# A change to a kernel

A Trainium2 kernel in raw Bass. Each change is traced through the code before it is run; then its result is given, and at the end why.

## The inputs

From the reference program:

~~~python
kernel_name = 'mk_gnn_preln_d1_gnn_r8_8262ed'
_drawn_inputs = setup_inputs
def setup_inputs(seed: int=0):
    np.random.seed(seed)
    _w = jnp.asarray
    def _rec_inputs():
        import jax
        import jax.numpy as jnp
        _gk = jax.random.key(seed)
        x = -0.0002117 + 1 * jax.random.normal(jax.random.fold_in(_gk, 1), (6250, 512), jnp.float32)
        src = jax.random.randint(jax.random.fold_in(_gk, 2), (100000,), 0, 6250, jnp.int32)
        dst = jax.random.randint(jax.random.fold_in(_gk, 3), (100000,), 0, 6250, jnp.int32)
        _o = jnp.argsort(dst, stable=True)
        src = src[_o]
        dst = dst[_o]
        return (x, src, dst)
    x, src, dst = _rec_inputs()
    def _L0_gnn_setup():
        import jax, jax.numpy as jnp
        import numpy as np
        N = 6250
        E = 20000
        D = 512
        H = 512
        NEG_SLOPE = 0.01
        def _cheb_norm(src, dst, n):
            deg = jax.ops.segment_sum(jnp.ones((src.shape[0],), jnp.float32), src, num_segments=n)
            dinv = jnp.where(deg > 0, jax.lax.rsqrt(jnp.maximum(deg, 1.0)), 0.0)
            return -dinv[src] * dinv[dst]
        def _cheb_conv(x, src, dst, norm, W0, W1, b):
            def prop(h):
                return jax.ops.segment_sum(h[src] * norm[:, None], dst, num_segments=x.shape[0])
            out = x @ W0
            tx1 = prop(x)
            out = out + tx1 @ W1
            return out + b
        def _layer_norm(x, gamma, beta, eps=1e-05):
            mu = jnp.mean(x, axis=-1, keepdims=True)
            var = jnp.mean(jnp.square(x - mu), axis=-1, keepdims=True)
            return (x - mu) * jax.lax.rsqrt(var + eps) * gamma + beta
        key = jax.random.key(seed)
        ks = jax.random.split(key, 8)
        s_in = 1.0 / np.sqrt(D)
        s_h = 1.0 / np.sqrt(H)
        x = jax.random.normal(ks[0], (N, D), jnp.float32)
        edge_index = jax.random.randint(ks[1], (2, E), 0, N, dtype=jnp.int64)
        return {'x': x, 'W1_0': jax.random.normal(ks[2], (D, H), jnp.float32) * s_in, 'W1_1': jax.random.normal(ks[3], (D, H), jnp.float32) * s_in, 'b1': jnp.zeros((H,), jnp.float32), 'gamma': jnp.ones((H,), jnp.float32), 'beta': jnp.zeros((H,), jnp.float32), 'W2_0': jax.random.normal(ks[4], (H, H), jnp.float32) * s_h, 'W2_1': jax.random.normal(ks[5], (H, H), jnp.float32) * s_h, 'b2': jnp.zeros((H,), jnp.float32), 'edge_index': edge_index}
    _L0_gnn_all = _L0_gnn_setup()
    _L0_gnn_in = {k: v for k, v in _L0_gnn_all.items() if k in ('W1_0', 'W1_1', 'b1', 'gamma', 'beta', 'W2_0', 'W2_1', 'b2')}
    del _L0_gnn_all
    return {'x': x, 'src': src, 'dst': dst, 'L0_gnn_W1_0': _L0_gnn_in['W1_0'], 'L0_gnn_W1_1': _L0_gnn_in['W1_1'], 'L0_gnn_b1': _L0_gnn_in['b1'], 'L0_gnn_gamma': _L0_gnn_in['gamma'], 'L0_gnn_beta': _L0_gnn_in['beta'], 'L0_gnn_W2_0': _L0_gnn_in['W2_0'], 'L0_gnn_W2_1': _L0_gnn_in['W2_1'], 'L0_gnn_b2': _L0_gnn_in['b2']}
def setup_inputs(seed=0):
    import zlib
    import numpy as np
    out = dict(_drawn_inputs(seed))
    spreads = {'L0_gnn_b1': (0.0, 0.1),
     'L0_gnn_gamma': (1.0, 0.2),
     'L0_gnn_beta': (0.0, 0.1),
     'L0_gnn_b2': (0.0, 0.1)}
    factors = {}
    for name, (base, spread) in spreads.items():
        noise = np.random.default_rng([zlib.crc32(name.encode()), seed]).standard_normal(out[name].shape)
        drawn = base * np.exp(spread * noise) if base else spread * noise
        out[name] = jnp.asarray(drawn.astype(out[name].dtype))
    for name, factor in factors.items():
        out[name] = (out[name] * factor).astype(out[name].dtype)
    return out
~~~

## The kernel

This version passes the check below. Parts that the changes do not touch are left out, as marked.

~~~python
from contextlib import ExitStack
import concourse.bass as bass
from concourse import mybir
F32 = mybir.dt.float32
F32R = mybir.dt.float32r
I32 = mybir.dt.int32
U32 = mybir.dt.uint32
BF16 = mybir.dt.bfloat16
ALU = mybir.AluOpType
ACT = mybir.ActivationFunctionType
AX_X = mybir.AxisListType.X
P = 128
EPS = 1e-5
SLOPE = 0.01
class Count:
    def __init__(self, sem, base=0):
        self.sem, self.base, self.n = sem, base, 0
    def add(self, instruction):
        instruction.then_inc(self.sem, 1)
        self.n += 1
    def settle(self, engine):
        engine.wait_ge(self.sem, self.base + self.n)
def gnn_kernel(nc, x, src, dst, W10, W11, b1, gamma, beta, W20, W21, b2, out):
    N, D = x.shape
    E = src.shape[0]
    KC = D // P
    TR = 125
    NT = N // TR
    TA = 112
    ACT_ROWS = 48
    XG = (0, 2) + tuple(range(5, NT + 1, 5))
    NG = len(XG) - 1
    DVE_TILES = (4, 9, 14, 19, 24, 29, 34, 39, 44, 49)
    DVE_AT = (2, 4, 7, 9, 11, 14, 16, 18, 21, 23)
    TURN_AT = 18
    RW = D + 2
    EP = 125
    EC = E // EP
    HC = 32
    HT = EC // HC
    SLOTS = 15
    SHORT = SLOTS - 1
    GROUP = SHORT + 3 * SLOTS
    S = -(-E // P)
    REST = E - (S - 1) * P
    FB = S // P
    NC = 53
    K = NC - 1
    BASE_MAX = N - P
    NEAR = N - 2 * P
    STATIC = 120
    SPLIT = (0, 1, 4, 6, 7, 9, 10, 12, 13, 14)
    NS = len(SPLIT)
    FULL = tuple(c for c in range(SLOTS) if c not in SPLIT)
    NB = 3
    NH = 9
    NSC = 6
    HD = D // 2
    GW = 5
    TILE_SHIFT = 22
    TILE_MUL = -(-2**TILE_SHIFT // NT)
# ... lines 62 to 68 left out
    table = [nc.dram_tensor(f"table{n}", [N, w], F32, kind="Internal").ap() for n, w in enumerate((RW, D))]
    node_scales = nc.dram_tensor("node_scales", [N, NSC], F32, kind="Internal").ap()
    ctx = ExitStack()
    with ctx:
        def sb(name, shape, dt=F32):
            return ctx.enter_context(nc.sbuf_tensor(name, shape, dt))
        def sem(name):
            return ctx.enter_context(nc.semaphore(name))
        at_rooms = 2 * SLOTS * RW
        ROOMS = 2 * KC + 4 + 2 + 2 + 3
        arena = sb("arena", [P, max(at_rooms + ROOMS * D + RW, NT * RW)])
        node_rows = arena[0:TR, 0:NT * RW].rearrange("p (t n) -> p t n", n=RW)
        nodes = node_rows[:, :, 0:D]
        def room(first, count):
            return arena[:, at_rooms + first * D:at_rooms + (first + count) * D].rearrange("p (c n) -> p c n", n=D)
        rows = [arena[:, u * SLOTS * RW:(u + 1) * SLOTS * RW].rearrange("p (c n) -> p c n", n=RW) for u in range(2)]
        weights_2 = [room(k * KC, KC) for k in range(2)]
# ... lines 86 to 97 left out
        weights_1 = [w_all[:, k * KC * D:(k + 1) * KC * D].rearrange("p (k n) -> p k n", n=D) for k in range(2)]
        weights = [weights_1, weights_2]
        ident = sb("ident", [P, P])
        iota_f = sb("iota_f", [P, P])
# ... lines 102 to 157 left out
        hi_rows_i, hi_rows = iota_i[0:SHORT, :], counts1[0:SHORT, :]
        hi_hots = w_all[0:TR, KC * D:KC * D + SHORT * P]
        hi_i, lo_f = idx_near[:, :], loc_near
        lo_hots = work[:, :, :].rearrange("p a b -> p (a b)")[:, 0:SHORT * NT].rearrange("p (c n) -> p c n", n=NT)
        first_factors = loc_all[:, S:S + SHORT]
        assert SHORT * P <= KC * D and S + SHORT <= (FB + 1) * P
        counts = [iota_i[:, :].bitcast(F32), counts1[:, :]]
        near_rows = [w_all[:, k * D:(k + 1) * D] for k in range(2)]
        iota_pairs = counts1[:, :].bitcast(BF16).rearrange("p (n c) -> p n c", c=2)
        def pair_hots(array):
            return array.bitcast(BF16)[:, 0:SHORT * P].rearrange("p (g n c) -> p g n c", n=P, c=2)
        near_dst = pair_hots(dst_rows[:, :])
        near_src = pair_hots(work[:, 3:5, :].rearrange("p a b -> p (a b)"))
        assert SHORT % 2 == 0 and SHORT * P <= 2 * (FB + 1) * P and SHORT * P <= 4 * D and NEAR == BASE_MAX - P
        ps = [ctx.enter_context(nc.psum_tensor(f"ps{n}", [P, 512], F32)) for n in range(8)]
        tx_ps, tr_ps, mm_ps, high_ps = [ps[0], ps[1]], ps[2], [ps[3], ps[4]], [ps[5], ps[6], ps[7]]
        hist_ps, misc_ps, count_ps = ps[5], ps[6], ps[4]
        src_ps, dst_ps, spread_ps = (ps[0], ps[1]), (ps[3], ps[4]), (ps[2], ps[7])
        s_src, s_dst, s_nxt, s_edges = sem("src_in"), sem("dst_in"), sem("nxt_in"), sem("chunk_edges_in")
        s_dhalf = sem("half_products_done")
        s_nstep, s_nidx, s_nhot = sem("near_steps"), sem("near_indices_ready"), sem("near_hots_ready")
        s_nsum, s_ncount, s_nrows = sem("near_counts_summed"), sem("near_counts_ready"), sem("near_rows_in")
        s_w = [sem(f"w{L}_in") for L in range(2)]
        s_vec = sem("bias_gamma_beta_in")
        s_iota = sem("iota_done")
        s_const = sem("constants_done")
        s_setup = sem("setup_steps")
        s_x = [sem(f"x_in{g}") for g in range(NG)]
        s_sums, s_mean, s_ssq = sem("row_sums_ready"), sem("mean_ready"), sem("row_squares_ready")
        s_ln = sem("vector_norm_steps")
        s_hhot, s_hist = sem("hist_hots_ready"), sem("hist_hots_used")
        s_histend = sem("hist_ready")
        s_post = sem("post_steps")
        s_vdeg, s_sqvdeg = sem("veps_deg_ready"), sem("sqrt_veps_deg_ready")
        s_deg1, s_sqdeg = sem("deg_ready"), sem("sqrt_deg_ready")
        s_factor, s_factor_out = sem("row_factors_ready"), sem("row_factors_out")
        s_scales, s_scal_out = sem("node_scales_ready"), sem("node_scales_out")
        s_ha, s_hd = sem("scalar_h_ready"), sem("vector_h_ready")
        s_viol, s_violsum = sem("viol_ready"), sem("viol_in_psum")
        s_base, s_basesum, s_flag = sem("base_ready"), sem("base_in_psum"), sem("flag_ready")
        s_idx, s_dsts = sem("slot_src_in"), sem("slot_dst_in")
        s_rows, s_dstrows = sem("slot_src_as_floats"), sem("slot_dst_as_floats")
        s_idxps, s_locps = sem("slot_src_turned"), sem("slot_dst_turned")
        s_idxr = sem("idx_ready")
        s_loc, s_loccol = sem("loc_ready"), sem("slot_dst_columns")
        s_first, s_spread, s_hihot = sem("first_factor_steps"), sem("sources_spread"), sem("source_hots_ready")
        s_group, s_fac = sem("factor_groups_in_psum"), sem("first_factors_ready")
        s_tab = sem("table0_out")
        s_gath = [[sem(f"slot_rows_in{u}_{c}") for c in range(SLOTS)] for u in range(2)]
        s_pass, s_dpass, s_apass = sem("pool_passed"), sem("vector_passed"), sem("scalar_passed")
        s_hot, s_full = sem("hot_ready"), sem("full_hot_ready")
        s_hotx, s_carry = sem("next_chunk_hot_ready"), sem("carry_ready")
        s_slot = sem("slot_summed")
        s_tx = sem("tx_in_psum")
        s_txs = sem("txs_ready")
        s_t1, s_txT = sem("txT_in_psum"), sem("txT_ready")
        s_own = [sem(f"own_rows_and_scales_in{u}") for u in range(2)]
        s_own_first = [sem(f"first_own_rows_in{u}") for u in range(2)]
        s_t2, s_ownT = sem("ownT_in_psum"), sem("ownT_ready")
        s_do, s_d1 = sem("own_dense_done"), sem("dense_in_psum")
        s_epi = sem("epilogue_steps")
        s_evar, s_estd = sem("epi_var_ready"), sem("epi_std_ready")
        s_hips, s_high, s_low = sem("high_in_psum"), sem("high_ready"), sem("low_ready")
        s_h1 = sem("h1_ready")
        s_slope, s_hs1 = sem("sloped_ready"), sem("hs1_ready")
        s_tab1 = sem("table1_out")
        s_xr = [sem(f"residual_in{u}") for u in range(2)]
        s_res = sem("residual_added")
        s_fin = sem("out_ready")
        s_out = sem("out_out")
        s_greset = sem("gen_rows_in_reset")
        s_gidx, s_ggath, s_gloc, s_ghot, s_gmm = (sem("gen_idx_copied"), sem("gen_rows_in"),
                                                  sem("gen_loc_ready"), sem("gen_hot_ready"),
                                                  sem("gen_slot_summed"))
        s_gload, s_gtx, s_gtxs, s_gt2, s_gownT = (sem("gen_own_in"), sem("gen_tx_in_psum"), sem("gen_txs_ready"),
                                                  sem("gen_ownT_in_psum"), sem("gen_ownT_ready"))
        s_gt1, s_gtxT, s_gd, s_gepi = (sem("gen_txT_in_psum"), sem("gen_txT_ready"), sem("gen_dense_in_psum"),
                                       sem("gen_epilogue_steps"))
        s_gvar, s_gstd, s_gh1, s_gslope = (sem("gen_var_ready"), sem("gen_std_ready"), sem("gen_h1_ready"),
                                           sem("gen_sloped_ready"))
        s_gfin, s_gout = sem("gen_chunk_ready"), sem("gen_chunk_out")
        block = ctx.enter_context(nc.Block())
        def col(a, t):
            return a[:, bass.ds(t, 1)]
        def slots_of(i):
            return SHORT if i % 4 == 0 and i < NC - 1 else SLOTS
        def first_slot(i):
            return i // 4 * GROUP + (SHORT + (i % 4 - 1) * SLOTS if i % 4 else 0)
        def splits_of(i):
            return tuple(c for c in SPLIT if c < slots_of(i))
        splits_in = [sum(len(splits_of(k)) for k in range(i)) for i in range(NC + 1)]
        split_slots = [(i, c) for i in range(NC) for c in splits_of(i)]
        def split_no(L, i, c):
            return L * splits_in[NC] + splits_in[i] + SPLIT.index(c)
        def slot_no(L, i):
            return L * S + first_slot(i)
        def summed(L, i, c):
            if i < 0:
                L, i = L - 1, i + NC
            return slot_no(L, i) + min(c, slots_of(i) - 1) + 1
        def split_summed(s):
            return summed(s // splits_in[NC], *split_slots[s % splits_in[NC]])
        def full_no(L, i, c):
            return (L * NC + i) * len(FULL) + FULL.index(c)
        def scale(i, n):
            return scal[:, bass.ds(i * NSC + n, 1)]
        def own_in(L, u, h):
            if L:
                return 16 * (2 * ((NC + 1) // 2 if u == 0 else NC // 2) - 1 + h + 1)
            return 16 * (2 * (h + 1) - 1)
        def use_no(L, u, h, c):
            uses = [i for i in range(u, NC, 2) if c < slots_of(i)]
            return L * len(uses) + uses.index(2 * h + u)
        def hotx_of(u):
            n = 2 * NS + u
            return hots[:, n * P:(n + 1) * P]
        def hotx_no(L, i):
            return L * (NC - 2) + i
        def hot_of(u, c):
            if c in SPLIT:
                n = u * NS + SPLIT.index(c)
                return hots[:, n * P:(n + 1) * P]
            n = u * (SLOTS - NS) + FULL.index(c)
            return hots_full[:, n * P:(n + 1) * P]
        def products(i, u):
            if i < NC - 1:
                return [(mm_ps[u][:, :], bass.ds(0, D))]
            return [(mm_ps[u][:, 0:HD], bass.ds(0, HD)), (tx_ps[1 - u][:, 0:HD], bass.ds(HD, HD))]
        def factor_of(i, u, c):
            return rows[u][:, c, D:D + 1] if i else first_factors[:, c:c + 1]
        K_EPI = 5
        def chunks_of(step):
            for i in range(NC):
                step(i, i % 2, i // 2)
        @block.sync
        def _(sp):
# ... lines 294 to 306 left out
                             array[FB * P * P:(S - 1) * P].rearrange("(p c) -> p c", c=P)).then_inc(s, 16)
                sp.dma_start(target[S - 1 - FB * P:S - FB * P, FB * P:FB * P + REST],
                             array[(S - 1) * P:E].rearrange("(p c) -> p c", c=REST)).then_inc(s, 16)
            sp.wait_ge(s_setup, 3)
            for g in range(1, NG):
                if g == 3:
                    slot_rows(src, idx_all, s_idx)
                elif g == 5:
                    slot_rows(dst, dst_rows, s_dsts)
                t0, t1 = XG[g] if g > 1 else 0, XG[g + 1]
                sp.wait_ge(s_ha, sum(t not in DVE_TILES for t in range(t1)))
                if any(t in DVE_TILES for t in range(t1)):
                    sp.wait_ge(s_hd, sum(t in DVE_TILES for t in range(t1)))
                for n0, n1 in parts:
                    sp.dma_start(table_rows[n0:n1, t0:t1, :], node_rows[n0:n1, t0:t1, :]).then_inc(s_tab, 16)
            sp.wait_ge(s_tab, 2 * 16 * (NG - 1))
            sp.wait_ge(s_factor, 1)
            with nc.allow_non_contiguous_dma(reason="the factor in each row of the table"):
                for n0, n1 in ((ACT_ROWS, TA), (TA, TR)):
                    sp.dma_start(table_rows[n0:n1, :, D:RW], factors[n0:n1, :, :]).then_inc(s_factor_out, 16)
            def load_second_weights():
                sp.wait_ge(s_group, 1)
                sp.dma_start(weights[0][1], W11.rearrange("(k p) n -> p k n", p=P)).then_inc(s_w[0], 16)
            def first_node(i):
                return sp.value_load(base_i[0:1, bass.ds(i, 1)], min_val=0, max_val=BASE_MAX)
            def load_own(L, i, u):
                first = first_node(i)
                if L or i >= 2:
                    sp.dma_start(own[u], table[L][bass.ds(first, P), 0:D]).then_inc(s_own[u], 16)
                if L == 0:
                    sp.dma_start(scal[:, bass.ds(i * NSC, NSC)],
                                 node_scales[bass.ds(first, P), :]).then_inc(s_own[u], 16)
            def load_residual(i, u):
                sp.dma_start(xin[u], x[bass.ds(first_node(i), P), :]).then_inc(s_xr[u], 16)
            def store_chunk(array, i, s):
                if i == NC - 1:
                    sp.dma_start(array[BASE_MAX:N, :], stage).then_inc(s, 16)
                else:
                    sp.dma_start(array[bass.ds(first_node(i), P), :], stage).then_inc(s, 16)
            sp.wait_ge(s_base, 1)
            for u in range(2):
                sp.dma_start(own[u], table[0][bass.ds(first_node(u), P), 0:D]).then_inc(s_own_first[u], 16)
            sp.dma_start(weights[0][0], W10.rearrange("(k p) n -> p k n", p=P)).then_inc(s_w[0], 16)
            sp.wait_ge(s_scal_out, 16)
            sp.wait_ge(s_tab, 2 * 16 * (NG - 1))
            def general(L):
                if L == 0:
                    load_second_weights()
                    for target, array in ((bias1, b1), (gam, gamma), (bet, beta), (bias2, b2)):
                        sp.dma_start(target, array.partition_broadcast(P)).then_inc(s_vec, 16)
                    for k, w in enumerate((W20, W21)):
                        sp.dma_start(weights[1][k], w.rearrange("(k p) n -> p k n", p=P)).then_inc(s_w[1], 16)
                    for u in range(2):
                        sp.wait_ge(s_own_first[u], 16)
                with sp.Fori(0, NC) as i:
                    n = L * NC + i
                    sp.wait_ge(s_gout, 16 * (n + 1))
                    first = first_node(i)
                    sp.dma_start(own[0], table[L][bass.ds(first, P), 0:D]).then_inc(s_gload, 16)
                    if L == 0:
                        sp.dma_start(scal[:, bass.ds(i * NSC, NSC)],
                                     node_scales[bass.ds(first, P), :]).then_inc(s_gload, 16)
                    else:
                        sp.dma_start(xin[0], x[bass.ds(first, P), :]).then_inc(s_gload, 16)
                    sp.wait_ge(s_gfin, n + 2)
                    sp.dma_start((out if L else table[1])[bass.ds(first, P), :], stage).then_inc(s_gout, 16)
                sp.wait_ge(s_gout, 16 * ((L + 1) * NC + 1))
            def layer(L):
                if L == 1:
                    sp.wait_ge(s_tab1, 16 * (NC + 1))
                load_own(L, 0, 0)
                load_own(L, 1, 1)
                if L == 0:
                    load_second_weights()
                    for target, array in ((bias1, b1), (gam, gamma), (bet, beta), (bias2, b2)):
                        sp.dma_start(target, array.partition_broadcast(P)).then_inc(s_vec, 16)
                else:
                    load_residual(0, 0)
                    load_residual(1, 1)
                    for k in range(2):
                        sp.dma_start(near_rows[k], table[1][NEAR + k * P:NEAR + (k + 1) * P, :]).then_inc(s_nrows, 16)
                sp.wait_ge(s_t2, L * NC + 1)
                load_own(L, 2, 0)
                sp.wait_ge(s_t2, L * NC + 2)
                load_own(L, 3, 1)
                if L == 0:
                    for k, w in enumerate((W20, W21)):
                        sp.dma_start(weights[1][k], w.rearrange("(k p) n -> p k n", p=P)).then_inc(s_w[1], 16)
                array, s, s_ready = (out, s_out, s_fin) if L else (table[1], s_tab1, s_hs1)
                for i in range(NC):
                    if i <= NC - 5:
                        sp.wait_ge(s_t2, L * NC + i + 3)
                        load_own(L, i + 4, i % 2)
                    sp.wait_ge(s_ready, i + 3)
                    store_chunk(array, i, s)
                    if L == 1 and i <= NC - 3:
                        load_residual(i + 2, i % 2)
            sp.wait_ge(s_flag, 1)
            bad = sp.value_load(flag_i[0:1, 0:1], min_val=0, max_val=1)
            with sp.If(bad > 0):
                general(0)
                general(1)
            with sp.If(bad < 1):
                layer(0)
                layer(1)
                sp.wait_ge(s_out, 16 * (NC + 1))
        @block.gpsimd
        def _(pool):
            nc.gpsimd.iota(iota_i[:, :], pattern=[[1, P]], base=0, channel_multiplier=0).then_inc(s_iota, 1)
            nc.gpsimd.iota(part_i[:, :], pattern=[[1, 1]], base=0, channel_multiplier=1).then_inc(s_iota, 1)
# ... lines 417 to 434 left out
            for c in range(SHORT):
                nc.gpsimd.indirect_dma_start(
                    out=rows[0][:, c, 0:D], out_offset=None, in_=table[0][:, :],
                    in_offset=bass.IndirectOffsetOnAxis(ap=idx_all[:, c:c + 1].bitcast(U32), axis=0),
                ).then_inc(s_gath[0][c], 16)
            def general(L):
                if L == 1:
                    pool.wait_ge(s_gout, 16 * (NC + 1))
                else:
                    pool.wait_ge(s_tab, 2 * 16 * (NG - 1))
                    pool.wait_ge(s_factor_out, 48)
                with pool.Fori(0, NC) as i:
                    n = L * NC + i
                    with pool.Fori(0, EC) as e:
                        m = n * EC + e
                        pool.wait_ge(s_gmm, m + 1)
                        nc.gpsimd.tensor_copy(gen_idx[:, :], src_i[:, bass.ds(e, 1)]).then_inc(s_gidx, 1)
                        pool.wait_ge(s_gidx, m + 1)
                        pool.sem_inc(s_pass, 1)
                        nc.gpsimd.indirect_dma_start(
                            out=gen_rows[:, 0:RW if L == 0 else D], out_offset=None, in_=table[L][:, :],
                            in_offset=bass.IndirectOffsetOnAxis(ap=gen_idx[:, 0:1].bitcast(U32), axis=0),
                        ).then_inc(s_ggath, 16)
                    pool.wait_ge(s_gmm, (n + 1) * EC + 1)
                    pool.sem_inc(s_pass, 1)
                    nc.gpsimd.inc_swdge_sem([s_ggath], [16 * EC], mode="sub")
                    pool.sem_inc(s_greset, 1)
            def layer(L):
                if L == 1:
                    pool.wait_ge(s_tab1, 16 * (NC - 1))
                    pool.wait_ge(s_nidx, 1)
                else:
                    pool.wait_ge(s_factor_out, 48)
                for i in range(1 - L, NC):
                    u = i % 2
                    near = L == 1 and i == 0
                    if L == 1 and i == 1:
                        pool.wait_ge(s_tab1, 16 * (NC + 1))
                    for c in range(slots_of(i)):
                        if c % GW == 0 and near:
                            pool.wait_ge(s_slot, summed(0, NC - 1, c + GW - 1))
                        elif c % GW == 0 and (L or i >= 2):
                            pool.wait_ge(s_slot, summed(L, i - 2, c + GW - 1))
                        n = first_slot(i) + c
                        rn = REST if n == S - 1 else P
                        nc.gpsimd.indirect_dma_start(
                            out=rows[u][0:rn, c, 0:RW if L == 0 else D], out_offset=None, in_=table[L][0:NEAR if near else N, :],
                            in_offset=bass.IndirectOffsetOnAxis(
                                ap=(idx_near if near else idx_all)[0:rn, n:n + 1].bitcast(U32), axis=0),
                        ).then_inc(s_gath[u][c], 16)
# ... lines 485 to 493 left out
        def _(act):
            with nc.allow_non_contiguous_dma(reason="single edges of the edge list"):
                for n, at in enumerate((SHORT * P - 1, SHORT * P + P)):
                    act.dma_start(edge_i[0:1, n, :].rearrange("p (g j) -> p g j", j=4),
                                  bass.AP(dst.tensor, at, [[E, 1], [GROUP * P, K // 4], [SLOTS * P, 4]])
                                  ).then_inc(s_edges, 16)
                act.wait_ge(s_setup, 1)
# ... lines 501 to 507 left out
            def act_tiles(g):
                return [t for t in range(XG[g], XG[g + 1]) if t not in DVE_TILES]
# ... lines 510 to 526 left out
            def row_relus(g):
                for t in act_tiles(g):
                    nc.scalar.activation(nodes[:, t, :], nodes[:, t, :], ACT.Relu, bias=col(nmean, t)).then_inc(s_ha, 1)
# ... lines 530 to 551 left out
            act.wait_ge(s_scales, 1)
            act.dma_start(node_scales.rearrange("(p t) c -> p (t c)", t=NT),
                          scal_all[:, :, :].rearrange("p t c -> p (t c)")).then_inc(s_scal_out, 16)
            act.wait_ge(s_locps, 1)
            nc.scalar.copy(loc_all[:, 0:4 * P], dst_ps[0][:, :]).then_inc(s_loccol, 1)
            nc.scalar.copy(loc_all[:, 4 * P:S], dst_ps[1][:, 0:S - 4 * P]).then_inc(s_loccol, 1)
            def general(L):
                with act.Fori(0, NC) as i:
                    n = L * NC + i
                    act.wait_ge(s_gload, 32 * (n + 1))
                    act.wait_ge(s_gtx, n + 1)
                    act.sem_inc(s_apass, 1)
                    nc.scalar.activation(txs, tx_ps[0][:, :], ACT.Copy, scale=scale(i, 4 if L else 0)).then_inc(s_gtxs, 1)
                    act.wait_ge(s_gt2, n + 1)
                    nc.scalar.copy(ownT[0], tr_ps[:, :]).then_inc(s_gownT, 1)
                    act.wait_ge(s_gt1, n + 1)
                    nc.scalar.copy(txT, tr_ps[:, :]).then_inc(s_gtxT, 1)
                    if L == 0:
                        act.wait_ge(s_gvar, i + 1)
                        nc.scalar.activation(std[:, 0:1], veps[:, 0:1], ACT.Sqrt).then_inc(s_gstd, 1)
                        act.wait_ge(s_gh1, i + 1)
                        act.sem_inc(s_apass, 1)
                        nc.scalar.activation(sloped, mm_ps[0][:, :], ACT.Copy, scale=scale(i, 3)).then_inc(s_gslope, 1)
            def round_row(L, i, to, u, c):
                if L == 0:
                    return nc.scalar.activation(to, rows[u][:, c, 0:D], ACT.Copy, scale=factor_of(i, u, c))
                return nc.scalar.copy(to, rows[u][:, c, 0:D])
            def make_high(L, i, u, h, which):
                for c in which:
                    s = split_no(L, i, c)
                    a = s % NH
                    act.wait_ge(s_gath[u][c], 16 * (use_no(L, u, h, c) + 1))
                    if s >= NB:
                        act.wait_ge(s_low, s - NB + 1)
                    round_row(L, i, high_ps[s % NB][:, :].bitcast(F32R), u, c).then_inc(s_hips, 1)
                    if s >= NH and s % 3 == 0:
                        act.wait_ge(s_slot, split_summed(s - NH + 2))
                    round_row(L, i, high[a], u, c).then_inc(s_high, 1)
            def take_tx(L, i, u):
                n = L * NC + i
                act.wait_ge(s_tx, n + 1)
                if i == NC - 1:
                    act.wait_ge(s_slot, summed(L, i, SLOTS))
                if n:
                    act.wait_ge(s_t1, n)
                if L == 0 and i <= 1:
                    act.wait_ge(s_own[u], own_in(0, u, 0))
                act.sem_inc(s_apass, 1)
                nc.scalar.activation(txs, tx_ps[u][:, :], ACT.Copy, scale=scale(i, 4 if L else 0)).then_inc(s_txs, 1)
                if i == NC - 2:
                    nc.scalar.copy(carry, tx_ps[u][:, :]).then_inc(s_carry, 1)
            def copy_txT(L, i):
                n = L * NC + i
                act.wait_ge(s_t1, n + 1)
                if n:
                    act.wait_ge(s_d1, n)
                nc.scalar.copy(txT, tr_ps[:, :]).then_inc(s_txT, 1)
            def copy_own(L, i, u):
                n = L * NC + i
                act.wait_ge(s_t2, n + 1)
                if n >= 2:
                    act.wait_ge(s_do, n if i == 0 else n - 1)
                nc.scalar.copy(ownT[u], tr_ps[:, :]).then_inc(s_ownT, 1)
            def take_std(i):
                act.wait_ge(s_evar, i + 1)
                nc.scalar.activation(std[:, 0:1], veps[:, 0:1], ACT.Sqrt).then_inc(s_estd, 1)
            def make_sloped(i, u):
                for n, (mm, cols) in enumerate(products(i, u)):
                    act.wait_ge(s_h1, i + 1 + n)
# ... lines 621 to 624 left out
            def layer(L):
                def act_step(i, u, h):
                    def highs(a0, a1):
                        make_high(L, i, u, h, splits_of(i)[a0:a1])
                    highs(0, 1)
                    if L == 0 and i >= 2:
                        make_sloped(i - 2, u)
                    highs(1, 2)
                    if i >= 1:
                        take_tx(L, i - 1, 1 - u)
                    copy_own(L, i, u)
                    highs(2, 4)
                    if i >= 1:
                        copy_txT(L, i - 1)
                    highs(4, 9)
                    if L == 0 and i >= 1:
                        take_std(i - 1)
                    highs(9, NS)
                chunks_of(act_step)
                take_tx(L, NC - 1, 0)
                copy_txT(L, NC - 1)
                if L == 0:
                    make_sloped(NC - 2, 1)
                if L == 0:
                    take_std(NC - 1)
                    make_sloped(NC - 1, 0)
# ... lines 651 to 661 left out
        def _(dve):
# ... lines 663 to 745 left out
            def hist_hots(t, to, n, ids):
                columns = bass.ds(t * HC, HC)
                dve.wait_ge(s_hist, t + 1)
                nc.vector.tensor_tensor(
# ... lines 750 to 753 left out
            def tile_stats(t):
                dve.wait_ge(s_x[max(g for g in range(NG) if XG[g] <= t)], 32)
                norm.add(nc.vector.bn_stats(stats[0:TR, 0, :], nodes[:, t, :]))
# ... lines 757 to 760 left out
            def tile_relu(t):
# ... lines 762 to 764 left out
                norm.add(nc.vector.tensor_scalar(col(row_ssq, t), mv[0:TR, 1:2], float(D), None, ALU.mult))
            first = Count(s_first)
            edge_ids()
            for t in range(HT):
# ... lines 769 to 777 left out
                if t == TURN_AT:
                    dve.wait_ge(s_rows, 1)
                    first.add(nc.vector.tensor_scalar(hi_rows_i, loc_all[0:SHORT, 0:P], float(TILE_MUL), None, ALU.mult))
                    first.settle(dve)
                    first.add(nc.vector.tensor_single_scalar(hi_rows_i, hi_rows_i, TILE_SHIFT, ALU.logical_shift_right))
                    first.settle(dve)
                    first.add(nc.vector.tensor_copy(hi_rows, hi_rows_i))
            def source_hots(n):
                c0, c1 = 4 * n, min(4 * n + 4, SHORT)
# ... lines 787 to 789 left out
            def second_halves():
                dve.wait_ge(s_idxr, 2)
                first.add(nc.vector.tensor_scalar(hi_i, idx_all[:, 0:SHORT], float(TILE_MUL), None, ALU.mult))
                first.settle(dve)
                first.add(nc.vector.tensor_single_scalar(hi_i, hi_i, TILE_SHIFT, ALU.logical_shift_right))
                first.settle(dve)
                first.add(nc.vector.scalar_tensor_tensor(out=lo_f, in0=hi_i, scalar=-float(NT), in1=idx_all[:, 0:SHORT],
                                                         op0=ALU.mult, op1=ALU.add))
                first.settle(dve)
                first.add(nc.vector.tensor_tensor(lo_hots, iota_f[:, 0:NT].unsqueeze(1).to_broadcast([P, SHORT, NT]),
                                                  lo_f.unsqueeze(2).to_broadcast([P, SHORT, NT]), ALU.is_equal))
            def take_factors():
                dve.wait_ge(s_group, 1)
                first.settle(dve)
                for bank, (c0, c1) in enumerate(((0, 10), (10, SHORT))):
                    first.add(nc.vector.tensor_tensor(
                        lo_hots[:, c0:c1, :], lo_hots[:, c0:c1, :],
                        spread_ps[bank][:, 0:(c1 - c0) * NT].rearrange("p (c n) -> p c n", n=NT), ALU.mult))
                first.settle(dve)
                nc.vector.reduce_sum(first_factors, lo_hots, AX_X).then_inc(s_fac, 1)
            post = Count(s_post)
# ... lines 811 to 888 left out
            def count_second():
                dve.wait_ge(s_nsum, 1)
                hots_near(near_src, 1)
# ... lines 892 to 896 left out
            def one_hot(i, u, c, factor=None, near=False):
# ... lines 898 to 900 left out
                return nc.vector.tensor_scalar(hot_of(u, c), iota_f[:, :], loc, factor, ALU.is_equal, ALU.mult)
            def hots_of(L, i, first, end):
                for c in range(first, min(end, slots_of(i))):
                    if c in SPLIT:
                        one_hot(i, i % 2, c, near=L == 1 and i == 0).then_inc(s_hot, 1)
# ... lines 906 to 925 left out
            def general(L):
                with dve.Fori(0, NC) as i:
                    n = L * NC + i
                    dve.wait_ge(s_greset, n + 1)
                    dve.sem_inc(s_dpass, 1)
                    with dve.Fori(0, EC) as e:
                        m = n * EC + e
                        dve.wait_ge(s_gmm, m + 1)
                        nc.vector.tensor_tensor(gen_loc[:, :], dst_f[:, bass.ds(e, 1)],
                                                base_f[0:EP, bass.ds(i, 1)], ALU.subtract).then_inc(s_gloc, 1)
                        dve.wait_ge(s_gloc, m + 1)
                        if L == 0:
                            dve.wait_ge(s_ggath, 16 * (e + 1))
                            nc.vector.tensor_scalar(gen_hot, iota_f[0:EP, :], gen_loc[:, 0:1],
                                                    gen_rows[:, D:D + 1], ALU.is_equal, ALU.mult).then_inc(s_ghot, 1)
                        else:
                            nc.vector.tensor_scalar(gen_hot, iota_f[0:EP, :], gen_loc[:, 0:1], None,
                                                    ALU.is_equal).then_inc(s_ghot, 1)
                    mm = mm_ps[0][:, :]
                    dve.wait_ge(s_vec, 64)
                    dve.wait_ge(s_gload, 32 * (n + 1))
                    dve.wait_ge(s_gd, n + 1)
                    dve.wait_ge(s_gout, 16 * (n + 1))
                    dve.sem_inc(s_dpass, 1)
                    if L == 0:
                        epi = Count(s_gepi, i * K_EPI)
                        epi.add(nc.vector.scalar_tensor_tensor(out=mm, in0=mm, scalar=scale(i, 1), in1=bias1,
                                                               op0=ALU.mult, op1=ALU.add))
                        epi.settle(dve)
                        epi.add(nc.vector.bn_stats(stats[:, 0, :], mm))
                        epi.settle(dve)
                        dve.sem_inc(s_dpass, 1)
                        epi.add(nc.vector.bn_aggr(mv[:, :], stats[:, 0, :]))
                        epi.settle(dve)
                        nc.vector.tensor_scalar_add(veps[:, 0:1], mv[:, 1:2], EPS).then_inc(s_gvar, 1)
                        epi.add(nc.vector.scalar_tensor_tensor(out=mm, in0=mm, scalar=mv[:, 0:1], in1=gam,
                                                               op0=ALU.subtract, op1=ALU.mult))
                        dve.wait_ge(s_gstd, i + 1)
                        epi.add(nc.vector.reciprocal(veps[:, 1:2], std[:, 0:1]))
                        epi.settle(dve)
                        nc.vector.scalar_tensor_tensor(out=mm, in0=mm, scalar=veps[:, 1:2], in1=bet, op0=ALU.mult,
                                                       op1=ALU.add).then_inc(s_gh1, 1)
                        assert epi.n == K_EPI
                        dve.wait_ge(s_gslope, i + 1)
                        dve.sem_inc(s_dpass, 1)
                        nc.vector.scalar_tensor_tensor(out=stage, in0=mm, scalar=scale(i, 2), in1=sloped,
                                                       op0=ALU.mult, op1=ALU.max).then_inc(s_gfin, 1)
                    else:
                        nc.vector.scalar_tensor_tensor(out=mm, in0=mm, scalar=scale(i, 5), in1=xin[0], op0=ALU.mult,
                                                       op1=ALU.add).then_inc(s_res, 1)
                        dve.wait_ge(s_res, i + 1)
                        nc.vector.tensor_tensor(stage, mm, bias2, ALU.add).then_inc(s_gfin, 1)
# ... lines 978 to 1028 left out
            def residual_last(i, u, h):
                dve.wait_ge(s_xr[u], 16 * (h + 1))
                nc.vector.tensor_tensor(xin[u], xin[u], bias2, ALU.add).then_inc(s_res, 1)
# ... lines 1032 to 1109 left out
        def _(pe):
# ... lines 1111 to 1114 left out
            def dense(to, source, w, start, stop):
                return dense_cols(to[:, :], bass.ds(0, D), source, w, start, stop)
            def dense_cols(to, cols, source, w, start, stop):
                for k in range(KC):
                    last = nc.tensor.matmul(to, source[:, k * P:(k + 1) * P], w[:, k, cols],
                                            start=start and k == 0, stop=stop and k == KC - 1)
                return last
# ... lines 1122 to 1155 left out
            nc.tensor.matmul(misc_ps[0:1, 128:129], viol[:, 0:1], ones[0:EP, 0:1], start=True,
                             stop=True).then_inc(s_violsum, 1)
            pe.wait_ge(s_base, 1)
            nc.tensor.matmul(misc_ps[:, 192:192 + NC], ones_row[:, :], chunk_f[:, 0, :], start=True,
                             stop=True).then_inc(s_basesum, 1)
            pe.wait_ge(s_first, 3)
            spread(0)
            spread(1)
            for n in (2, 3):
                pe.wait_ge(s_hihot, n - 1)
                spread(n)
            pe.wait_ge(s_hihot, 4)
            pe.wait_ge(s_factor, 1)
            for c in range(SHORT):
                bank, at = divmod(c, 10)
                last = nc.tensor.matmul(spread_ps[bank][:, at * NT:(at + 1) * NT], hi_hots[:, c * P:(c + 1) * P],
                                        factors[:, :, 0], start=True, stop=True)
            last.then_inc(s_group, 1)
            pe.wait_ge(s_flag, 1)
            bad = pe.value_load(flag_i[0:1, 0:1], min_val=0, max_val=1)
            zero_row = zeros_b[:, 0:1].to_broadcast([P, D])
            def general(L):
                pe.wait_ge(s_w[L], 32)
                with pe.Fori(0, NC) as i:
                    n = L * NC + i
                    pe.wait_ge(s_greset, n + 1)
                    pe.wait_ge(s_gfin, n + 1)
                    nc.tensor.matmul(tx_ps[0][:, :], zeros_b[:, :], zero_row, start=True, stop=False)
                    with pe.Fori(0, EC) as e:
                        m = n * EC + e
                        pe.wait_ge(s_ggath, 16 * (e + 1))
                        pe.wait_ge(s_ghot, m + 1)
                        nc.tensor.matmul(tx_ps[0][:, :], gen_hot, gen_rows[:, 0:D], start=False,
                                         stop=False).then_inc(s_gmm, 1)
                    nc.tensor.matmul(tx_ps[0][:, :], zeros_b[:, :], zero_row, start=False, stop=True).then_inc(s_gtx, 1)
                    pe.wait_ge(s_gload, 32 * (n + 1))
                    transposes(tr_ps, own[0]).then_inc(s_gt2, 1)
                    pe.wait_ge(s_gownT, n + 1)
                    dense(mm_ps[0], ownT[0], weights[L][0], True, False)
                    pe.wait_ge(s_gtxs, n + 1)
                    transposes(tr_ps, txs).then_inc(s_gt1, 1)
                    pe.wait_ge(s_gtxT, n + 1)
                    dense(mm_ps[0], txT, weights[L][1], False, True).then_inc(s_gd, 1)
            def count_near(k):
                pe.wait_ge(s_nhot, 2 + k)
# ... lines 1201 to 1218 left out
            def close(u):
                nc.tensor.matmul(tx_ps[u][:, 0:P], zeros_b[:, 0:P], zeros_b[:, 0:P], start=False, stop=True,
                                 skip_group_check=True).then_inc(s_tx, 1)
            def transpose_tx(L, i):
                pe.wait_ge(s_txs, L * NC + i + 1)
                if i <= NC - 2:
                    pe.wait_ge(s_ownT, L * NC + i + 2)
                transposes(tr_ps, txs).then_inc(s_t1, 1)
            def transpose_own(L, i, u, h):
                if i >= 2:
                    pe.wait_ge(s_txT, L * NC + i - 1)
                elif i == 1:
                    pe.wait_ge(s_ownT, L * NC + 1)
                elif L == 1:
                    pe.wait_ge(s_txT, NC)
                if L == 0 and h == 0:
                    pe.wait_ge(s_own_first[u], 16)
                else:
                    pe.wait_ge(s_own[u], own_in(L, u, h))
                transposes(tr_ps, own[u]).then_inc(s_t2, 1)
            def dense_own(L, i, u):
                if L == 0 and i == 1:
                    pe.wait_ge(s_ncount, 2)
                pe.wait_ge(s_fin if L else s_hs1, i + 1)
                pe.wait_ge(s_ownT, L * NC + i + 1)
                if i == NC - 1:
                    pe.wait_ge(s_carry, L + 1)
                for mm, cols in products(i, u):
                    last = dense_cols(mm, cols, ownT[u], weights[L][0], True, False)
                last.then_inc(s_do, 1)
            def dense_tx(L, i, u):
                pe.wait_ge(s_txT, L * NC + i + 1)
                parts = products(i, u)
                for n, (mm, cols) in enumerate(parts):
                    last = dense_cols(mm, cols, txT, weights[L][1], False, True)
                    last.then_inc(s_d1 if n == len(parts) - 1 else s_dhalf, 1)
            def layer(L):
                def slots(i, u, h, c0, c1):
                    for c in range(c0, min(c1, slots_of(i))):
                        hot = hot_of(u, c)
                        if c == 0:
                            pe.wait_ge(s_hot, split_no(L, i, max(k for k in SPLIT if k < 10)) + 1)
                            if L:
                                pe.wait_ge(s_full, full_no(L, i, max(f for f in FULL if f < 10)) + 1)
                        if c == 10:
                            pe.wait_ge(s_hot, split_no(L, i, splits_of(i)[-1]) + 1)
                            if L:
                                pe.wait_ge(s_full, full_no(L, i, FULL[-1]) + 1)
                        if c in SPLIT:
                            a = split_no(L, i, c) % NH
                            pe.wait_ge(s_high, split_no(L, i, c) + 1)
                            nc.tensor.matmul(tx_ps[u][:, :], hot, high[a], start=c == 0, stop=False)
                            pe.wait_ge(s_low, split_no(L, i, c) + 1)
                            last = nc.tensor.matmul(tx_ps[u][:, :], hot, low[a], start=False, stop=i >= NC - 2 and c == SLOTS - 1)
                        else:
                            if L:
                                pe.wait_ge(s_gath[u][c], 16 * (use_no(L, u, h, c) + 1))
                            else:
                                pe.wait_ge(s_full, full_no(L, i, c) + 1)
                            last = nc.tensor.matmul(tx_ps[u][:, :], hot, rows[u][:, c, 0:D],
                                                    start=c == 0, stop=i >= NC - 2 and c == SLOTS - 1)
                        last.then_inc(s_slot, 1)
                def step(i, u, h):
                    slots(i, u, h, 0, 4)
                    if i >= 1:
                        transpose_tx(L, i - 1)
                    dense_own(L, i, u)
                    slots(i, u, h, 4, 6)
                    if i >= 1:
                        dense_tx(L, i - 1, 1 - u)
                    slots(i, u, h, 6, 11)
                    if L == 0 and i == 0:
                        count_near(0)
                    if i <= NC - 2:
                        transpose_own(L, i + 1, 1 - u, h + u)
                    if i == NC - 1:
                        carried(L, u)
                    slots(i, u, h, 11, SLOTS)
                    if L == 0 and i == 0:
                        count_near(1)
                    if L == 1 and i == 0:
                        add_near(u)
                    if i <= NC - 3:
                        next_first(L, i, u)
                    elif i == NC - 2:
                        close(u)
                if L == 0:
                    pe.wait_ge(s_fac, 1)
                transpose_own(L, 0, 0, 0)
                chunks_of(step)
                transpose_tx(L, NC - 1)
                dense_tx(L, NC - 1, 0)
            with pe.If(bad > 0):
                general(0)
                general(1)
            with pe.If(bad < 1):
                pe.wait_ge(s_w[0], 32)
                layer(0)
                pe.wait_ge(s_w[1], 32)
                pe.wait_ge(s_hs1, NC + 2)
                layer(1)
_INS = ['x', 'src', 'dst', 'L0_gnn_W1_0', 'L0_gnn_W1_1', 'L0_gnn_b1', 'L0_gnn_gamma', 'L0_gnn_beta',
        'L0_gnn_W2_0', 'L0_gnn_W2_1', 'L0_gnn_b2']
def kernel(**inputs):
    import numpy as _np
    import concourse.bacc as _bacc
    from concourse import mybir as _mybir
    from concourse.bass_utils import run_bass_kernel_spmd as _run
    nc = _bacc.Bacc("TRN2", target_bir_lowering=False, num_devices=1)
    arrays, args = {}, []
    for name in _INS:
        a = _np.ascontiguousarray(inputs[name])
        arrays[f"in_{name}_dram"] = a
        args.append(nc.dram_tensor(f"in_{name}_dram", a.shape, _mybir.dt.from_np(a.dtype), kind="ExternalInput").ap())
    shape = inputs['x'].shape
    args.append(nc.dram_tensor("out_0_dram", shape, _mybir.dt.from_np(_np.dtype("float32")),
                               kind="ExternalOutput").ap())
    gnn_kernel(nc, *args)
    r = _run(nc, [arrays], core_ids=[0])
    return r.results[0]["out_0_dram"]
~~~

## The check

Each version is built for the chip and then run in the instruction-level simulator with its race detector on. The run must end, and the outputs must be finite and agree with the reference within bounds. A version can fail by a data race, a semaphore race, a deadlock, NaN or inf, wrong values, a read of memory that it has not written, or a refusal by the build. The simulator fills memory that was never written with NaN and refuses most reads of bytes that still belong to an earlier tile.

## Change 1, to the kernel above

~~~diff
--- before.py
+++ after.py
@@ -177,7 +177,7 @@
         s_dhalf = sem("half_products_done")
         s_nstep, s_nidx, s_nhot = sem("near_steps"), sem("near_indices_ready"), sem("near_hots_ready")
         s_nsum, s_ncount, s_nrows = sem("near_counts_summed"), sem("near_counts_ready"), sem("near_rows_in")
-        s_w = [sem(f"w{L}_in") for L in range(2)]
+        s_w10, s_w11, s_w2 = sem("w10_in"), sem("w11_in"), sem("w2_in")
         s_vec = sem("bias_gamma_beta_in")
         s_iota = sem("iota_done")
         s_const = sem("constants_done")
@@ -326,7 +326,7 @@
                     sp.dma_start(table_rows[n0:n1, :, D:RW], factors[n0:n1, :, :]).then_inc(s_factor_out, 16)
             def load_second_weights():
                 sp.wait_ge(s_group, 1)
-                sp.dma_start(weights[0][1], W11.rearrange("(k p) n -> p k n", p=P)).then_inc(s_w[0], 16)
+                sp.dma_start(weights[0][1], W11.rearrange("(k p) n -> p k n", p=P)).then_inc(s_w11, 16)
             def first_node(i):
                 return sp.value_load(base_i[0:1, bass.ds(i, 1)], min_val=0, max_val=BASE_MAX)
             def load_own(L, i, u):
@@ -346,7 +346,7 @@
             sp.wait_ge(s_base, 1)
             for u in range(2):
                 sp.dma_start(own[u], table[0][bass.ds(first_node(u), P), 0:D]).then_inc(s_own_first[u], 16)
-            sp.dma_start(weights[0][0], W10.rearrange("(k p) n -> p k n", p=P)).then_inc(s_w[0], 16)
+            sp.dma_start(weights[0][0], W10.rearrange("(k p) n -> p k n", p=P)).then_inc(s_w10, 16)
             sp.wait_ge(s_scal_out, 16)
             sp.wait_ge(s_tab, 2 * 16 * (NG - 1))
             def general(L):
@@ -355,7 +355,7 @@
                     for target, array in ((bias1, b1), (gam, gamma), (bet, beta), (bias2, b2)):
                         sp.dma_start(target, array.partition_broadcast(P)).then_inc(s_vec, 16)
                     for k, w in enumerate((W20, W21)):
-                        sp.dma_start(weights[1][k], w.rearrange("(k p) n -> p k n", p=P)).then_inc(s_w[1], 16)
+                        sp.dma_start(weights[1][k], w.rearrange("(k p) n -> p k n", p=P)).then_inc(s_w2, 16)
                     for u in range(2):
                         sp.wait_ge(s_own_first[u], 16)
                 with sp.Fori(0, NC) as i:
@@ -391,7 +391,7 @@
                 load_own(L, 3, 1)
                 if L == 0:
                     for k, w in enumerate((W20, W21)):
-                        sp.dma_start(weights[1][k], w.rearrange("(k p) n -> p k n", p=P)).then_inc(s_w[1], 16)
+                        sp.dma_start(weights[1][k], w.rearrange("(k p) n -> p k n", p=P)).then_inc(s_w2, 16)
                 array, s, s_ready = (out, s_out, s_fin) if L else (table[1], s_tab1, s_hs1)
                 for i in range(NC):
                     if i <= NC - 5:
@@ -1175,7 +1175,11 @@
             bad = pe.value_load(flag_i[0:1, 0:1], min_val=0, max_val=1)
             zero_row = zeros_b[:, 0:1].to_broadcast([P, D])
             def general(L):
-                pe.wait_ge(s_w[L], 32)
+                if L:
+                    pe.wait_ge(s_w2, 32)
+                else:
+                    pe.wait_ge(s_w10, 16)
+                    pe.wait_ge(s_w11, 16)
                 with pe.Fori(0, NC) as i:
                     n = L * NC + i
                     pe.wait_ge(s_greset, n + 1)
@@ -1239,6 +1243,8 @@
             def dense_own(L, i, u):
                 if L == 0 and i == 1:
                     pe.wait_ge(s_ncount, 2)
+                if L == 0 and i == 0:
+                    pe.wait_ge(s_w10, 16)
                 pe.wait_ge(s_fin if L else s_hs1, i + 1)
                 pe.wait_ge(s_ownT, L * NC + i + 1)
                 if i == NC - 1:
@@ -1247,6 +1253,8 @@
                     last = dense_cols(mm, cols, ownT[u], weights[L][0], True, False)
                 last.then_inc(s_do, 1)
             def dense_tx(L, i, u):
+                if L == 0 and i == 0:
+                    pe.wait_ge(s_w11, 16)
                 pe.wait_ge(s_txT, L * NC + i + 1)
                 parts = products(i, u)
                 for n, (mm, cols) in enumerate(parts):
@@ -1312,9 +1320,8 @@
                 general(0)
                 general(1)
             with pe.If(bad < 1):
-                pe.wait_ge(s_w[0], 32)
                 layer(0)
-                pe.wait_ge(s_w[1], 32)
+                pe.wait_ge(s_w2, 32)
                 pe.wait_ge(s_hs1, NC + 2)
                 layer(1)
 _INS = ['x', 'src', 'dst', 'L0_gnn_W1_0', 'L0_gnn_W1_1', 'L0_gnn_b1', 'L0_gnn_gamma', 'L0_gnn_beta',
~~~

### Trace

1. The diff, in order.
 - Semaphore list: `s_w[0]`, `s_w[1]` become `s_w10`, `s_w11`, `s_w2`.
 - `load_second_weights`: the W11 load into `weights[0][1]` (second half of `w_all`) increments `s_w11`.
 - The W10 load into `weights[0][0]` (first half of `w_all`) increments `s_w10`.
 - `general(0)` on sync and `layer(0)` on sync: W20 and W21 increment `s_w2`.
 - `general(L)` on PE: waits `s_w2` 32, or `s_w10` 16 and `s_w11` 16.
 - `dense_own`: waits `s_w10` 16 at L=0, i=0. `dense_tx`: waits `s_w11` 16 at L=0, i=0.
 - PE entry to `layer(0)`: the wait on `s_w[0]` 32 goes. Entry to `layer(1)` waits `s_w2` 32.

2. Names and counts. Printed users of `s_w` are the W10 load, the W11 load, two W20/W21 loops, the wait in `general`, and two waits in the `pe.If`. All are rewritten. Omitted lines could hold another; no printed line shows one. The semaphore total: 28 up to and including the 11 `s_x` (XG has 12 entries, NG = 11), 66 through `s_tab`, 96 with the 30 `s_gath`, and 152 at the end of the list. The new total is 153, below the 256 that the Trainium skill's overview gives.

3. Values. W10 is one DMA, so `s_w10` reaches 16. W11 is loaded once, either in `general(0)` or in `layer(0)`, and the two `sp.If` bodies exclude each other, so `s_w11` reaches 16. W20 and W21 bring `s_w2` to 32. Each wait is for the full total of its semaphore, so no partial set of increments can meet it.

4. Does every read of W10 follow its wait? The reader in layer 0 is `dense_cols(mm, cols, ownT[u], weights[L][0], True, False)` in `dense_own`. The first call is step(0,0,0), after `slots(i, u, h, 0, 4)`, and it now begins with `pe.wait_ge(s_w10, 16)`. Later calls, i=26 or i=52, come after it on the same PE stream. The wait precedes the matmuls, so their weight loads sit behind it too. Closed by the wait.

5. Does every read of W11 follow its wait? `dense_tx` at i=0 is called from step i=1 (`if i >= 1: dense_tx(L, i - 1, 1 - u)`), and it waits on `s_w11` first. The calls for i=1..52 come later; the last, after `chunks_of`, is i=52. No other printed PE line in layer 0 reads `weights[0][1]`. `add_near` is only called at L=1; `count_near` is partly unseen, but its operands `near_dst` and `near_src` are views of `dst_rows` and `work`, not `w_all`.

6. Can W11 land over the source hots? `hi_hots` lies in `w_all` from column KC*D, and its last readers are the 14 matmuls that end with `last.then_inc(s_group, 1)`. `load_second_weights` still begins `sp.wait_ge(s_group, 1)`. Unchanged.

7. What did the removed entry wait carry besides the weights? The W11 load was issued by sync after `s_base`, both `s_tab` waits, `s_scal_out` 16, `s_flag` and `s_group`. PE itself waits on `s_base` and `s_flag`, and issues the `s_group` work. The rest needs a test.

8. PE work now allowed before W11 lands: `pe.wait_ge(s_fac, 1)`, `transpose_own(0,0,0,0)`, slots 0 to 3, `dense_own(0)` once W10 is in, slots 4 to 13, `count_near(0)` and `count_near(1)`, `transpose_own(1)`, `next_first`, then slots 0 to 5 of chunk 1 with `transpose_tx(0)` and `dense_own(1)`.
 - `tr_ps` is ps[2], also `spread_ps[0]`. Vector reads it in `take_factors`, settles, and only then the reduction raises `s_fac`. Ordered.
 - `tx_ps[0]` and `tx_ps[1]` are ps[0] and ps[1], also `src_ps`. Readers that produce the indices are covered by `dve.wait_ge(s_idxr, 2)` in `second_halves`, before the lo_hots that `take_factors` multiplies. `s_fac` therefore follows. Exact producer lines are left out.
 - `mm_ps[0]` is ps[3], also `dst_ps[0]`. `dense_own` waits on `s_hs1` 1 and comes behind the hots, whose location columns come from `loc_all`; the full body of `one_hot` is left out, and the old weight wait was not a wait on `s_loccol` in any printed line.
 - `mm_ps[1]` is ps[4], also `count_ps`. `pe.wait_ge(s_ncount, 2)` at i=1 remains.

9. Is `own[0]` present at the first transpose? `transpose_own` at h=0, L=0 waits `s_own_first[u]` 16 for both u=0 and u=1. These loads fill `own[u]` fully. Closed by that wait.

10. Arena aliasing. The arena first holds `node_rows`, read by the table DMAs. Later writes in the rooms must follow those reads. Sync runs `sp.wait_ge(s_tab, 2 * 16 * (NG - 1))`, that is 320, before the `own` loads, so `s_own_first` already carries this to PE, and through `s_t2` and `s_tx` to Scalar. The old wait is not needed for it.

11. Scale columns. Does a Scalar or Vector read of `scal` lose its order? `take_tx` at L=0, i<=1 waits `s_own[u]` 16, the load of `scal`, issued after `s_scal_out`. Vector's uses for chunk 0 follow `s_d1`, behind `s_txT` and `s_txs`, hence behind that wait. For i=2, `transpose_own` waits own_in(0,0,1) = 48, which is 16 + 32. Intact.

12. A subtler effect: `load_own(0, 2, 0)` is issued after `s_t2` 1. Formerly `s_t2` 1 came after W11 had landed; now the chunk-0 `scal` DMA (16 on `s_own[0]`) may still be in flight when two more DMAs increment the same semaphore. Can `s_own[0]` 16 be met by the wrong ones? The Trainium skill says completion is not FIFO per issuing engine and warns of two DMAs in flight on one semaphore. But W11 landing never proved, by that rule, that the earlier `scal` DMA had landed, so the old version had the same exposure under strict unordered completion. If the checker instead treats one queue's DMAs as completing in issue order, which alone lets W11 stand for `scal`, then `scal` also completes before `load_own(2)`. In either model the change adds no new pair. `s_own[1]` with `load_own(3)` after `s_t2` 2 is the same case.

13. `s_scal_out`. The DMA reads `scal_all`; its placement is in omitted lines. `s_own_first` does not imply `s_scal_out`, so `copy_own(0)` may now write `ownT[0]` while that DMA still reads. No printed line aliases the two. `txs` is written only after `s_own[0]` 16, which follows `s_scal_out`. The question stays open only for unseen placement.

14. Later effects. `s_d1` 1 still follows both W10 and W11 waits. Vector's epilogue is still behind `s_d1`. `s_t2` 2 may come earlier, so W20/W21 can be issued earlier into `weights_2`, rooms in the arena; their former contents are node rows, covered by `s_tab` 320 on sync itself. The `near_rows` load into `w_all` still waits on `s_tab1` of all chunks.

15. Deadlock. W10 is issued after `s_base`, with no wait on layer work. W11 is issued after `s_flag`, two own/scale loads and `s_group`, which PE raises before the `If`. Sync's first wait on `s_t2` comes after W11. PE's waits in `dense_own` and `dense_tx` can always be met.

16. General path. Waiting for 16 and 16 replaces 32, and `general(1)` waits 32 on `s_w2`. Same coverage.

17. Weighing. Every weight read keeps a wait on its own full total, the semaphores fit, and no cycle forms. The riskiest new access is the early chunk-0 work: transposes into ps[2] and matmuls into ps[0] before W11 lands, closed by `pe.wait_ge(s_fac, 1)` and `s_own_first`. The residual risk is an unseen alias of `scal_all`, or the `s_own` increments of step 12. The forecast is a pass.

Verdict before the run: it passes the check (chance of passing: 87 in 100).

### Result

The version failed with a semaphore race.

~~~text
SemaphoreRace: Activation (I-9886) waits for semaphore $209 own_rows_and_scales_in0 >= 16, which can be met by SP (I-264) (incremented it to 16) and also by SP (I-304) (incremented it to 48): on hardware the wait may pass after either.
~~~

## Trying a fix

Activation's wait in `take_tx(0, 0, 0)` needs `s_own[0]` at 16, meant for chunk 0's `scal` load. The message names a second source: `load_own(0, 2, 0)` adds 32, ending at 48. Sync issues that pair after `s_t2` 1. Formerly PE raised it behind `s_w[0]` 32. W11 was queued after the `scal` load; each engine's strongly ordered increment follows its earlier writes, so W11's full count proved `scal` landed. Removing the entry wait broke this; step 12 wrongly dismissed W11 as evidence. Now increments from different DMAs can mix to 16 across engines. `load_own(0, 3, 1)` can also be in flight together with chunk 1's `scal` load on `s_own[1]`. A repair must order both later loads after the first 16. A sync wait in `load_own` does so without delaying PE for W11.

~~~diff
--- before.py
+++ after.py
@@ -331,4 +331,6 @@
                 return sp.value_load(base_i[0:1, bass.ds(i, 1)], min_val=0, max_val=BASE_MAX)
             def load_own(L, i, u):
+                if L == 0 and 2 <= i <= 3:
+                    sp.wait_ge(s_own[u], 16)
                 first = first_node(i)
                 if L or i >= 2:
~~~

Sync now waits for `s_own[u]` 16 before chunks 2 and 3 add to it, when only the `scal` load can have raised it. Their increments are therefore ordered after those that Activation counts. The totals 16, 48 and later stay as they were. No cycle forms, because both `scal` loads are already issued and wait for nothing. The remaining risk is an unseen alias that the old entry wait also ordered, such as one of `scal_all`. Chance of passing: 87 in 100.

The patched version passed the check.

The run confirms that the two waits in `load_own` let the check pass; it does not show the `s_own[1]` half needed by itself, and the patched version was not run on a chip. The patch cures the fault: each later pair is issued only after the first 16 has arrived. The try's "A repair must order both later loads after the first 16" is stricter than the rule: the first scale loads could instead count on semaphores of their own, which the later loads never increment. It gives up the overlap of those loads, and of the sync instructions behind them, with a first scale load still in flight. PE's split waits on W10 and W11 stay.

## Why change 1 failed

The deciding rule is in the Trainium skill's DMA page: the engines finish independently, so a later DMA's increments can fill a count while part of `scal` is stale, but each increment lands after all earlier writes of its engine. W11 and the scale load each span 128 partitions, hence 16 engines, so the old chain held on the chip. Without it the chip is exposed too (not run).

The trace in hindsight. Step 12 reached the exact place and dismissed it: "W11 landing never proved, by that rule, that the earlier `scal` DMA had landed". It used the warning that completion is not FIFO and skipped the strongly ordered increment on the same page. Its other branch rests on a premise that the chip does not meet: order within each engine gives no order between 16 engines, so `load_own(2)` can raise the semaphore while another engine still owes its `scal` increment. "The change adds no new pair" was therefore false.

Step 7 asked what the removed wait carried beyond the weights, and steps 8 to 11 followed buffers without carrying the first scale load through `s_t2` to sync; only step 12 did. Step 11 called the `take_tx` wait intact without listing every increment able to meet 16, and its order for Vector's reads of `scal` rested on the same wait. Step 17 then named the early transposes and matmuls as the riskiest new access, and left the `s_own` increments as a residual. The printed order of `load_own(L, 0, 0)`, `load_second_weights()` and `sp.wait_ge(s_t2, L * NC + 1)` shows the loss. The patched version guards `s_own[1]` too.

To carry over. When a wait on a DMA's semaphore is removed or moved later, list the earlier DMAs whose landing it also proved, and check each wait for a partial count on a semaphore that later DMAs can now increment while those are still in flight.
